# A change to a kernel

A Trainium2 kernel in Tile. Each change is traced through the code before it is run; then its result is given, and at the end why.

## The inputs

From the reference program:

~~~python
kernel_name = 'mk_adj_preln_d2_adj_512_3f3451'
def setup_inputs(seed: int = 0):
    np.random.seed(seed)
    _w = jnp.asarray
    def _rec_inputs():
        import jax
        import jax.numpy as jnp
        _gk = jax.random.key(seed)
        x = -0.0002928 + 1 * jax.random.normal(jax.random.fold_in(_gk, 1), (32, 512, 512), jnp.float32)
        _a = jax.random.bernoulli(jax.random.fold_in(_gk, 2), 0.0078125, (512, 512))
        _af = _a.astype(jnp.float32)
        adj = _af
        return x, adj
    x, adj = _rec_inputs()
    def _L0_gnn_setup():
        import jax, jax.numpy as jnp
        import numpy as np
        B, N, D, H = (4, 2048, 512, 8)
        HD = D // H
        key = jax.random.key(seed)
        ks = jax.random.split(key, 10)
        x = jax.random.normal(ks[0], (B, N, D), dtype=jnp.float32)
        adj = (jax.random.uniform(ks[1], (N, N)) < 0.1).astype(jnp.float32)
        s = 1.0 / np.sqrt(D)
        Wq = jax.random.normal(ks[2], (D, D), dtype=jnp.float32) * s
        Wk = jax.random.normal(ks[3], (D, D), dtype=jnp.float32) * s
        Wv = jax.random.normal(ks[4], (D, D), dtype=jnp.float32) * s
        Wo = jax.random.normal(ks[5], (D, D), dtype=jnp.float32) * s
        bq = jnp.zeros((D,), jnp.float32)
        bk = jnp.zeros((D,), jnp.float32)
        bv = jnp.zeros((D,), jnp.float32)
        bo = jnp.zeros((D,), jnp.float32)
        return {'x': x, 'adj': adj, 'Wq': Wq, 'bq': bq, 'Wk': Wk, 'bk': bk, 'Wv': Wv, 'bv': bv, 'Wo': Wo, 'bo': bo}
    _L0_gnn_all = _L0_gnn_setup()
    _L0_gnn_in = {k: v for k, v in _L0_gnn_all.items() if k in ('Wq', 'bq', 'Wk', 'bk', 'Wv', 'bv', 'Wo', 'bo', )}
    del _L0_gnn_all
    def _L1_gnn_setup():
        import jax, jax.numpy as jnp
        import numpy as np
        ALPHA = 0.2
        key = jax.random.key(seed)
        k0, k1, k2, k3 = jax.random.split(key, 4)
        B, N, C, F = (64, 1024, 512, 512)
        x = jax.random.normal(k0, (B, N, C), dtype=jnp.float32)
        W = jax.random.normal(k1, (C, F), dtype=jnp.float32) * (1.414 / np.sqrt(C + F))
        a = jax.random.normal(k2, (2 * F, 1), dtype=jnp.float32) * (1.414 / np.sqrt(2 * F + 1))
        beta = jnp.ones((1,), dtype=jnp.float32)
        mask = (jax.random.uniform(k3, (N, N)) < 0.3).astype(jnp.float32)
        return {'x': x, 'W': W, 'a': a, 'beta': beta, 'mask': mask}
    _L1_gnn_all = _L1_gnn_setup()
    _L1_gnn_in = {k: v for k, v in _L1_gnn_all.items() if k in ('W', 'a', 'beta', )}
    del _L1_gnn_all
    return {
        "x": x,
        "adj": adj,
        "L0_gnn_Wq": _L0_gnn_in["Wq"],
        "L0_gnn_bq": _L0_gnn_in["bq"],
        "L0_gnn_Wk": _L0_gnn_in["Wk"],
        "L0_gnn_bk": _L0_gnn_in["bk"],
        "L0_gnn_Wv": _L0_gnn_in["Wv"],
        "L0_gnn_bv": _L0_gnn_in["bv"],
        "L0_gnn_Wo": _L0_gnn_in["Wo"],
        "L0_gnn_bo": _L0_gnn_in["bo"],
        "L1_gnn_W": _L1_gnn_in["W"],
        "L1_gnn_a": _L1_gnn_in["a"],
        "L1_gnn_beta": _L1_gnn_in["beta"],
    }
~~~

## The kernel

This version passes the check below. Parts that the changes do not touch are left out, as marked.

~~~python
from contextlib import ExitStack
import concourse.bass as bass
import concourse.tile as tile
from concourse import mybir
from concourse.bass import ts
from concourse.masks import make_identity
from concourse._compat import with_exitstack
F32 = mybir.dt.float32
BF16 = mybir.dt.bfloat16
I32 = mybir.dt.int32
AF = mybir.ActivationFunctionType
ALU = mybir.AluOpType
AX = mybir.AxisListType
BY_HAND = {mybir.EngineType.PE, mybir.EngineType.DVE}
P = 128
HD = 64
NEG = -1e9
EPS = 1e-5
ALPHA = 0.2
BIG = 3.0e38
VS = 2.0 ** 60
RMAX = 2.0 ** 60
H = 256
A11, A12, NA22, S1, S2, S3, S4 = range(7)
def product(nc, out, lhsT, rhs, start=True, stop=True, onto=False):
    for s in range(0, out.shape[0], HD):
        nc.tensor.matmul(
            out[s : s + HD], lhsT[:, s : s + HD], rhs, start=start, stop=stop, skip_group_check=onto
        )
def bcast_rows(ap, n):
    return bass.AP(tensor=ap.tensor, offset=ap.offset, ap=[[0, P], [1, n]])
# ... lines 32 to 49 left out
):
    nc = tc.nc
    B, N, D = x.shape
    T = N // P
    C = D // P
    NP = D // P
    const = ctx.enter_context(tc.tile_pool(name="const", bufs=1))
    def ctile(shape, name, dt=F32):
        return const.tile(shape, dt, name=name, tag=name)
    wq, wk, wv, wo = (ctile([P, 7, 2, H], n) for n in ("wq", "wk", "wv", "wo"))
    w1 = ctile([P, C, D], "w1")
    bq_c, bk_c, bv_c = ctile([P, C], "bq_c"), ctile([P, C], "bk_c"), ctile([P, C], "bv_c")
    for dst, src in ((bq_c, bq), (bk_c, bk), (bv_c, bv)):
# ... lines 63 to 68 left out
    ident = ctile([P, P], "ident")
    make_identity(nc, ident)
    ones = ctile([P, P], "ones")
    nc.gpsimd.memset(ones, 1.0)
    mhalf = ctile([P, T], "mhalf")
    nc.gpsimd.memset(mhalf, -0.5)
    adjT = ctile([P, T, N], "adjT", BF16)
    nmT = ctile([P, T, N], "nmT", BF16)
    edge8 = ctile([P, N], "edge8")
    wa1_r, wa2_r = ctile([P, D], "wa1_r"), ctile([P, D], "wa2_r")
    c_row = ctile([P, D], "c_row")
    fin = ctile([P, T, 2], "fin")
    dmax = ctile([P, 2, T], "dmax")
    rsum = ctile([P, B, NP], "rsum")
    bad = ctile([P, T], "bad")
    flag = ctile([1, 1], "flag", I32)
    def row_diag(work, col, name):
        dg = work.tile([P, T, P], F32, name="dg" + name, tag="dg", bufs=1)
        nc.vector.tensor_tensor(
            dg, ident.unsqueeze(1).to_broadcast([P, T, P]),
            col.unsqueeze(2).to_broadcast([P, T, P]), op=ALU.mult,
        )
        return dg
    def row_bcast(psum, dg, name):
        p = psum.tile([P, N], F32, name="pb" + name, tag="pd")
        product(nc, p, ones, dg.rearrange("p t n -> p (t n)"), start=True, stop=True)
        return p
    nc.vector.memset(fin, 0.0)
    nc.vector.memset(dmax, 0.0)
    fast = ExitStack()
    work = fast.enter_context(tc.tile_pool(name="work", bufs=2))
    psum = fast.enter_context(tc.tile_pool(name="psum", bufs=1, space=bass.MemoryType.PSUM))
    def wtile(shape, name, tag, bufs, dt=F32):
        return work.tile(shape, dt, name=name, tag=tag, bufs=bufs)
    clock = {"pe": 0.0, "dve": 0.0}
    spare = []
    def pe(us):
        clock["pe"] += us
        while True:
            for i, (key, ready, cost, fn) in enumerate(spare):
                if max(clock["dve"], ready) + cost <= clock["pe"] + 0.4:
                    spare.pop(i)
                    clock["dve"] = max(clock["dve"], ready) + cost
                    fn()
                    break
            else:
                return
    def dve(us):
        clock["dve"] = max(clock["dve"], clock["pe"]) + us
    def later(key, wait, cost, fn):
        spare.append((key, max(clock["dve"], clock["pe"]) + wait, cost, fn))
    def need(key):
        while any(k == key for k, *_ in spare):
            i = next(i for i, (k, *_) in enumerate(spare) if k == key)
            _, ready, cost, fn = spare.pop(i)
            clock["dve"] = max(clock["dve"], ready) + cost
            fn()
    adj_sb = []
    def load_adj():
        for t in range(T):
            r = wtile([P, N], f"adj_{t}", "at", 4)
            nc.sync.dma_start(r, adj[ts(t, P), :])
            adj_sb.append(r)
    def edges():
        e0 = wtile([P, T], "e0", "e0", 1)
        for t in range(T):
            nc.vector.tensor_reduce(e0[:, t : t + 1], adj_sb[t], axis=AX.X, op=ALU.max)
        nc.vector.tensor_scalar(e0, e0, 0.0, 1.0, op0=ALU.is_equal, op1=ALU.mult)
        pe0 = row_bcast(psum, row_diag(work, e0, "e0"), "e0")
        nc.vector.tensor_scalar(edge8, pe0, -(HD ** -0.5), HD ** -0.5, op0=ALU.mult, op1=ALU.add)
    def masks():
        for k in range(T):
            p = psum.tile([P, N], F32, name=f"pa_{k}", tag="x")
            for t in range(T):
                nc.tensor.transpose(p[:, ts(t, P)], adj_sb[t][:, ts(k, P)], ident)
            nc.scalar.copy(adjT[:, k, :], p)
            m = wtile([P, N], f"m_{k}", "y", 3)
            nc.vector.tensor_scalar(m, edge8, -(HD ** 0.5), 1.0, op0=ALU.mult, op1=ALU.add)
            nc.vector.tensor_tensor(m, p, m, op=ALU.max)
            nc.vector.tensor_scalar(nmT[:, k, :], m, -NEG, NEG, op0=ALU.mult, op1=ALU.add)
        for t in range(T):
            sq = wtile([P, N], f"sq_{t}", "y", 3)
            nc.vector.scalar_tensor_tensor(sq, adj_sb[t], -1.0, adj_sb[t], op0=ALU.add, op1=ALU.mult)
            nc.vector.tensor_reduce(
                bad[:, t : t + 1], sq, axis=AX.X, op=ALU.max, apply_absolute_value=True
            )
    def load_blocks(w, ap, name):
        a21 = wtile([P, 2, H], f"a21_{name}", "hn", 4)
        for dst, r, c in ((w[:, A11], 0, 0), (w[:, NA22], 1, 1), (a21, 0, 1), (w[:, A12], 1, 0)):
            nc.scalar.dma_start(dst, ap[ts(r, H), ts(c, H)].rearrange("(c p) f -> p c f", p=P))
        return a21
    def combine(eng, w, a21, scale=None):
        if scale is not None:
            for t in (w[:, A11], w[:, A12], w[:, NA22], a21):
                eng.tensor_scalar(t, t, scale, 1.0, op0=ALU.mult, op1=ALU.mult)
        eng.tensor_tensor(w[:, S1], a21, w[:, NA22], op=ALU.add)
        eng.tensor_tensor(w[:, S2], w[:, S1], w[:, A11], op=ALU.subtract)
        eng.tensor_tensor(w[:, S3], w[:, A11], a21, op=ALU.subtract)
        eng.tensor_tensor(w[:, S4], w[:, A12], w[:, S2], op=ALU.subtract)
        eng.tensor_scalar(w[:, NA22], w[:, NA22], -1.0, 1.0, op0=ALU.mult, op1=ALU.mult)
    def value_row(a21):
        nc.gpsimd.dma_start(c_row, bcast_rows(bo, D))
        p = psum.tile([P, D], F32, name="pc", tag="x")
        for c in range(C):
            r = wtile([P, P], f"bvr_{c}", "y", 3)
            nc.vector.tensor_copy(r, bv_c[:, c : c + 1].to_broadcast([P, P]))
            for o, blocks in enumerate(((wo[:, A11], wo[:, A12]), (a21, wo[:, NA22]))):
                product(
                    nc, p[:, ts(o, H)], r, blocks[c // 2][:, c % 2, :],
                    start=c == 0 and o == 0, stop=c == C - 1 and o == 1,
                )
        nc.vector.tensor_add(c_row, c_row, p)
    def row_constants():
        wa = wtile([P, 2, C], "wa", "wa", 1)
        for g in range(2):
            ar = wtile([P, D], f"a_{g}", "at", 4)
            nc.gpsimd.dma_start(ar, bass.AP(tensor=a.tensor, offset=a.offset + g * D, ap=[[0, P], [1, D]]))
            for c in range(C):
                scr = wtile([P, D], f"scr_{g}_{c}", "y", 3)
                nc.vector.tensor_tensor_reduce(
                    scr, w1[:, c, :], ar, 1.0, 0.0,
                    op0=ALU.mult, op1=ALU.add, accum_out=wa[:, g, c : c + 1],
                )
        for g, dst in ((0, wa1_r), (1, wa2_r)):
            p = row_bcast(psum, row_diag(work, wa[:, g, :], f"wa{g}"), f"wa{g}")
            nc.scalar.copy(dst, p)
    def stats(src, t, u, mv, rstd):
        st = wtile([P, 6], f"st_{u}_{t}", "st", 4)
        nc.vector.bn_stats(st, src)
        nc.vector.bn_aggr(mv, st)
        nc.vector.tensor_scalar_add(rstd, mv[:, 1:2], EPS)
        nc.gpsimd.tensor_tensor(rstd, rstd, mhalf[:, 0:1], op=ALU.pow)
    def load(b):
        xs = []
        for t in range(T):
            r = wtile([P, D], f"x_{b}_{t}", "x", 4)
            nc.sync.dma_start(r, x[b, ts(t, P), :])
            xs.append(r)
        return xs
    def norm0(b, xs):
        def first(t):
            mv = wtile([P, 2], f"mv0_{b}_{t}", "mv0", 4)
            rstd = wtile([P, 1], f"rs0_{b}_{t}", "rs0", 4)
            stats(xs[t], t, f"a{b}", mv, rstd)
            later(("x", b), 1.2, 0.55, lambda: second(t, mv, rstd))
        def second(t, mv, rstd):
            nc.vector.tensor_scalar(
                xs[t], xs[t], mv[:, 0:1], rstd, op0=ALU.subtract, op1=ALU.mult
            )
        for t in range(T):
            later(("x", b), 6.0, 1.0, lambda t=t: first(t))
    def pair(b, name, p, tag, bufs):
        return wtile([P, 2, N], f"{name}_{b}_{p}", tag, bufs)
    def block(pairs, k):
        i, j = divmod(k, 2)
        return pairs[i][:, :, ts(j, H)]
    def combos(b, name, pairs, tag):
        b11, b12, b21, b22 = (block(pairs, k) for k in range(4))
        t2, t3, t4 = (wtile([P, 2, H], f"{name}{i}_{b}", tag, 3) for i in (2, 3, 4))
        nc.gpsimd.tensor_tensor(t3, b22, b12, op=ALU.subtract)
        nc.gpsimd.tensor_tensor(b12, b12, b11, op=ALU.subtract)
        nc.gpsimd.tensor_tensor(t2, b22, b12, op=ALU.subtract)
        nc.gpsimd.tensor_tensor(t4, t2, b21, op=ALU.subtract)
        return {"b11": b11, "b21": b21, "b22": b22, "t1": b12, "t2": t2, "t3": t3, "t4": t4}
    def turn(b, st):
        xs = st["x"]
        need(("x", b))
        h = [pair(b, "hT", i, "hP", 2) for i in range(2)]
        def turned(p, c):
            for t in range(T):
                nc.tensor.transpose(p[:, ts(t, P)], xs[t][:, ts(c, P)], ident)
        p = psum.tile([P, 2, N], F32, name=f"pn0_{b}", tag="s")
        for c in range(2):
            turned(p[:, c, :], c)
            nc.scalar.activation(h[0][:, c, :], p[:, c, :], AF.Relu)
        p = psum.tile([P, N], F32, name=f"pn2_{b}", tag="x")
        turned(p, 2)
        nc.scalar.activation(h[1][:, 0, :], p, AF.Relu)
        p = psum.tile([P, 2, N], F32, name=f"pn3_{b}", tag="qz")
        turned(p[:, 0, :], 3)
        nc.scalar.activation(h[1][:, 1, :], p[:, 0, :], AF.Relu)
        pe(2.8)
        st["hT"] = combos(b, "tT", h, "tT")
    def seven(name, w, B, tokens, one, two):
        def times(p, a, bl, start, onto=False):
            for m in range(2):
                for c in range(2):
                    wb, hb = w[:, a, c, :], B[bl][:, c, :]
                    lhsT, rhs = (hb, wb) if tokens else (wb, hb)
                    product(
                        nc, p[:, ts(m, H)], lhsT[:, ts(m, P)], rhs,
                        start=start and m == 0 and c == 0, stop=m == 1 and c == 1, onto=onto,
                    )
            pe(1.73)
        def tile1(tag):
            return psum.tile([P, N], F32, name=f"{tag}_{name}", tag=tag)
        x_ = tile1("x")
        times(x_, A11, "b11", True)
        y_ = tile1("y")
        nc.scalar.copy(y_, x_)
        yield
        qz = psum.tile([P, 2, N], F32, name=f"qz_{name}", tag="qz")
        z_ = qz[:, 1, :]
        times(qz[:, 0, :], S1, "t1", True)
        q_ = wtile([P, N], f"q5_{name}", "q5", 1)
        nc.scalar.copy(q_, qz[:, 0, :])
        yield
        times(y_, S2, "t2", False, onto=True)
        nc.scalar.copy(z_, y_)
        yield
        times(x_, A12, "b21", False, onto=True)
        one(0, 0, x_)
        yield
        times(z_, S3, "t3", False, onto=True)
        two(1, 1, z_, q_)
        yield
        times(y_, S4, "b22", False, onto=True)
        two(0, 1, y_, q_)
        yield
        times(z_, NA22, "t4", False, onto=True)
        one(1, 0, z_)
    def halves(p):
        return p[:, 0:H], p[:, H:]
    def proj_q(b, st):
        q = st["qT"] = [wtile([P, N], f"qT_{b}_{f}", "qT", 4) for f in range(C)]
        def one(i, k, p):
            for m, ph in enumerate(halves(p)):
                f = 2 * i + m
                nc.vector.scalar_tensor_tensor(
                    q[f][:, ts(k, H)], ph, bq_c[:, f : f + 1], edge8[:, ts(k, H)],
                    op0=ALU.add, op1=ALU.mult,
                )
                dve(0.4)
        def two(i, k, p, r):
            for m, (ph, rh) in enumerate(zip(halves(p), halves(r))):
                f = 2 * i + m
                qh = q[f][:, ts(k, H)]
                nc.vector.scalar_tensor_tensor(
                    qh, ph, bq_c[:, f : f + 1], rh, op0=ALU.add, op1=ALU.add
                )
                dve(0.4)
                nc.gpsimd.tensor_tensor(qh, qh, edge8[:, ts(k, H)], op=ALU.mult)
        return seven(f"q{b}", wq, st["hT"], False, one, two)
    def proj_k(b, st):
        kT = st["kT"] = [wtile([P, N], f"kT_{b}_{f}", "kT", 5) for f in range(C)]
        def one(i, k, p):
            for m, ph in enumerate(halves(p)):
                f = 2 * i + m
                nc.scalar.activation(
                    kT[f][:, ts(k, H)], ph, AF.Identity, bias=bk_c[:, f : f + 1]
                )
        def two(i, k, p, r):
            for m, (ph, rh) in enumerate(zip(halves(p), halves(r))):
                f = 2 * i + m
                nc.vector.scalar_tensor_tensor(
                    kT[f][:, ts(k, H)], ph, bk_c[:, f : f + 1], rh, op0=ALU.add, op1=ALU.add
                )
                dve(0.4)
        return seven(f"k{b}", wk, st["hT"], False, one, two)
    def quarter(p):
        return p.rearrange("p (t f) -> p t f", t=2)
    def proj_v(b, st):
        v = st["v"] = [pair(b, "v", i, "vP", 2) for i in range(2)]
        def one(i, k, p):
            nc.scalar.copy(v[k][:, :, ts(i, H)], quarter(p))
        def two(i, k, p, r):
            nc.vector.tensor_tensor(v[k][:, :, ts(i, H)], quarter(p), quarter(r), op=ALU.add)
            dve(0.75)
        return seven(f"v{b}", wv, st["hT"], True, one, two)
    def scores(b, j, k, st, tag):
        p = psum.tile([P, 2, N], F32, name=f"ps_{b}_{j}_{k}", tag=tag)
        for s in range(2):
            rows = slice(s * HD, (s + 1) * HD)
            nc.tensor.matmul(
                p[:, s, :], st["kT"][j][rows, ts(k, P)], st["qT"][j][rows, :], start=True, stop=True
            )
        pe(1.25)
        e = wtile([P, 2, N], f"e_{b}_{j}_{k}", "e", 4)
        nc.vector.tensor_tensor(
            e, p, nmT[:, k, :].unsqueeze(1).to_broadcast([P, 2, N]), op=ALU.add
        )
        dve(1.14)
        nc.scalar.activation(e, e, AF.Exp)
        st["e"][j].append(e)
        if k == 1:
            st["es"][j] = wtile([P, 2, N], f"es_{b}_{j}", "es", 1)
        if k:
            one, es = (st["e"][j][0] if k == 1 else st["es"][j]), st["es"][j]
            for s in range(2):
                nc.gpsimd.tensor_tensor(es[:, s, :], one[:, s, :], e[:, s, :], op=ALU.add)
    def values(b, j, st, half):
        if half == 0:
            st["po"] = psum.tile([P, N], F32, name=f"po_{b}_{j}", tag="po")
        po, e, v = st["po"], st["e"][j], st["v"]
        for k in (0, 1) if half == 0 else (2, 3):
            for s in range(2):
                nc.tensor.matmul(
                    po[s * HD : (s + 1) * HD, :],
                    v[k // 2][:, k % 2, (2 * j + s) * HD : (2 * j + s + 1) * HD],
                    e[k][:, s, :], start=k == 0, stop=k == T - 1,
                )
        pe(1.72)
        if half == 1:
            finish(b, j, st)
    def finish(b, j, st):
        for n in range(b - 1, b + 1):
            need(("at", n))
        pd = psum.tile([P, N], F32, name=f"pd_{b}_{j}", tag="pd")
        for s in range(2):
            nc.tensor.matmul(
                pd[s * HD : (s + 1) * HD, :], ones[:, :HD], st["es"][j][:, s, :], start=True, stop=True
            )
        pe(0.86)
        if j % 2 == 0:
            st["o"].append(pair(b, "oT", j // 2, "oP", 3))
        o = st["o"][j // 2][:, j % 2, :]
        nc.scalar.copy(o, st["po"])
        rd = wtile([P, N], f"rd_{b}_{j}", "rd", 1)
        nc.vector.reciprocal(rd, pd)
        dve(3.3)
        junk = wtile([P, N], f"rj_{b}_{j}", "rj", 1, BF16)
        nc.scalar.activation(junk, rd, AF.Copy, accum_out=rsum[:, b, j : j + 1])
        nc.gpsimd.tensor_tensor(o, o, rd, op=ALU.mult)
        if j == NP - 1:
            st["oT"] = combos(b, "uT", st["o"], "uT")
    def residual(b, st):
        st["x1"] = []
        for i in range(2):
            r = pair(b, "x1", i, "x1", 2)
            nc.sync.dma_start(r, x[b, ts(i, H), :].rearrange("(t p) f -> p t f", p=P))
            for t in range(2):
                nc.gpsimd.tensor_tensor(r[:, t, :], r[:, t, :], c_row, op=ALU.add)
            st["x1"].append(r)
    def out_proj(b, st):
        x1 = st["x1"]
        st["mv"] = wtile([P, T, 2], f"mv1_{b}", "mv1", 2)
        st["s12"] = wtile([P, 2, T], f"s12_{b}", "s12", 2)
        st["hn"] = [None] * T
        def add(i, k, p):
            r = x1[k][:, :, ts(i, H)]
            nc.vector.scalar_tensor_tensor(r, quarter(p), 1.0 / VS, r, op0=ALU.mult, op1=ALU.add)
            dve(0.75)
        def one(i, k, p):
            add(i, k, p)
            if i == 1:
                norm1(b, st, (0, 1))
        def two(i, k, p, r):
            add(i, k, p)
            add(i, k, r)
            if i == 0:
                norm1(b, st, (2, 3))
        return seven(f"w{b}", wo, st["oT"], True, one, two)
    def norm1(b, st, rows):
        key = ("hn", b)
        def first(t):
            x1, mv = st["x1"][t // 2][:, t % 2, :], st["mv"][:, t, :]
            rstd = wtile([P, 1], f"rs1_{b}_{t}", "rs1", 4)
            stats(x1, t, f"b{b}", mv, rstd)
            later(key, 1.2, 0.16, lambda: second(t, x1, mv, rstd))
        def second(t, x1, mv, rstd):
            nb = wtile([P, 1], f"nb_{b}_{t}", "nb", 2)
            nc.vector.scalar_tensor_tensor(nb, mv[:, 0:1], -1.0, rstd, op0=ALU.mult, op1=ALU.mult)
            hn = wtile([P, D], f"hn_{b}_{t}", "hn", 4)
            nc.scalar.activation(hn, x1, AF.Relu, bias=nb, scale=rstd)
            st["hn"][t] = hn
            for g, r in ((0, wa1_r), (1, wa2_r)):
                later(key, 1.8, 0.75, lambda g=g, r=r: third(t, g, r))
        def third(t, g, r):
            scr = wtile([P, D], f"scr_{b}_{t}_{g}", "y", 3)
            nc.vector.tensor_tensor_reduce(
                scr, st["hn"][t], r, 1.0, 0.0, op0=ALU.mult, op1=ALU.add,
                accum_out=st["s12"][:, g, t : t + 1],
            )
        for t in rows:
            later(key, 0.0, 1.0, lambda t=t: first(t))
    def logits(b, st):
        need(("hn", b))
        s12 = st["s12"]
        dg = row_diag(work, s12[:, 0, :], f"s1_{b}")
        dve(0.65)
        def rest(k):
            z = wtile([P, N], f"at_{b}_{k}", "at", 4)
            nc.vector.scalar_tensor_tensor(
                z, st["ps1"], s12[:, 1, k : k + 1], adjT[:, k, :], op0=ALU.add, op1=ALU.mult
            )
            nc.vector.scalar_tensor_tensor(z, z, ALPHA, z, op0=ALU.mult, op1=ALU.max)
            nc.scalar.activation(z, z, AF.Exp)
            st["at"].append(z)
            if k == 1:
                st["as"] = wtile([P, N], f"as_{b}", "as", 1)
                nc.gpsimd.tensor_tensor(st["as"], st["at"][0], z, op=ALU.add)
            elif k > 1:
                nc.gpsimd.tensor_tensor(st["as"], st["as"], z, op=ALU.add)
        def spread():
            st["ps1"] = row_bcast(psum, dg, f"s1_{b}")
            pe(0.86)
            for k in range(T):
                later(("at", b), 0.3, 1.35, lambda k=k: rest(k))
        return spread
    def diagonal(b, st):
        need(("at", b))
        pd = psum.tile([P, T, HD], F32, name=f"pe_{b}", tag="x")
        for t in range(T):
            product(nc, pd[:, t, :], st["as"][:, ts(t, P)], ones[:, :HD], start=True, stop=True)
        pe(0.25)
        bd = wtile([P, T], f"bd_{b}", "bd", 2)
        nc.vector.tensor_scalar(bd, pd[:, :, 0], beta_b, 1.0, op0=ALU.mult, op1=ALU.mult)
        rd = wtile([P, T], f"rd1_{b}", "rd1", 2)
        nc.vector.reciprocal(rd, pd[:, :, 0])
        st["rd1"] = rd
        for k in range(T):
            d = st["at"][k][:, ts(k, P)]
            nc.vector.scalar_tensor_tensor(d, ident, bd[:, k : k + 1], d, op0=ALU.mult, op1=ALU.add)
        dve(2.0)
        nc.vector.scalar_tensor_tensor(fin, st["mv"], 0.0, fin, op0=ALU.mult, op1=ALU.add)
        nc.vector.tensor_tensor(dmax[:, 0, :], dmax[:, 0, :], pd[:, :, 0], op=ALU.max)
        nc.vector.tensor_tensor(dmax[:, 1, :], dmax[:, 1, :], rd, op=ALU.max)
    def gather(b, c, st):
        p = psum.tile([P, N], F32, name=f"pg_{b}_{c}", tag="xy"[c % 2])
        for k in range(T):
            product(
                nc, p, st["hn"][k][:, ts(c, P)], st["at"][k], start=k == 0, stop=k == T - 1
            )
        pe(3.43)
        if c % 2 == 0:
            st["g"].append(pair(b, "gT", c // 2, "hP", 2))
        g = st["g"][c // 2][:, c % 2, :]
        nc.scalar.copy(g, p)
        st["gT"].append(g)
    def final(b, t, st):
        p = psum.tile([P, D], F32, name=f"py_{b}_{t}", tag="xy"[t % 2])
        for c in range(C):
            product(
                nc, p, st["gT"][c][:, ts(t, P)], w1[:, c, :], start=c == 0, stop=c == C - 1
            )
        pe(3.43)
        r = st["rd1"][:, t : t + 1]
        y = wtile([P, D], f"y_{b}_{t}", "y", 3)
        nc.scalar.activation(y, p, AF.Exp, scale=r)
        nc.vector.tensor_scalar(y, y, 1.0, -1.0, op0=ALU.min, op1=ALU.add)
        nc.vector.scalar_tensor_tensor(y, p, r, y, op0=ALU.mult, op1=ALU.max)
        dve(1.9)
        nc.gpsimd.tensor_tensor(y, y, st["x1"][t // 2][:, t % 2, :], op=ALU.add)
        nc.sync.dma_start(out[b, ts(t, P), :], y)
    states = {}
    def new_state(b):
        states[b] = {
            "x": load(b), "e": [[] for _ in range(NP)], "es": {}, "o": [], "at": [], "g": [], "gT": [],
        }
    def unit(b, n, tags=("qz", "s")):
        s = states.get(b)
        j, second = divmod(n, 2)
        if s is not None:
            for k in range(2):
                scores(b, j, 2 * second + k, s, tags[k])
        if second:
            values(b, j, s, 0)
        elif j:
            values(b, j - 1, s, 1)
        elif b - 1 in states:
            values(b - 1, NP - 1, states[b - 1], 1)
    def step(b):
        cur, nxt = states.get(b), states.get(b + 1)
        prev, old = states.get(b - 1), states.get(b - 2)
        todo = list(range(8)) if cur is not None else [0] if prev is not None else []
        def att(n=1, tags=("s", "qz")):
            for _ in range(n):
                if todo:
                    unit(b, todo.pop(0), tags)
        def strassen(pieces, n=1, between=None, early=None):
            for i, _ in enumerate(pieces):
                if i == 0:
                    if early:
                        early()
                    att(n, ("qz", "s"))
                if i == 4 and between:
                    between()
        if cur is not None:
            strassen(proj_v(b, cur), between=old and (lambda: diagonal(b - 2, old)))
        else:
            att()
            if old is not None:
                diagonal(b - 2, old)
        if prev is not None:
            residual(b - 1, prev)
        att()
        if old is not None:
            for c in range(C):
                if c == 2:
                    att()
                gather(b - 2, c, old)
            att()
            for t in range(T):
                if t == 2:
                    att()
                final(b - 2, t, old)
        elif cur is not None:
            att()
        if nxt is not None:
            turn(b + 1, nxt)
        if b == 0:
            att(3)
        if b == 1:
            att(1)
        if prev is not None:
            strassen(out_proj(b - 1, prev))
            if b == 1:
                att(1)
        if b + 2 < B:
            new_state(b + 2)
            norm0(b + 2, states[b + 2]["x"])
        if nxt is not None:
            strassen(proj_k(b + 1, nxt))
        spread = logits(b - 1, prev) if prev is not None else None
        if nxt is not None:
            strassen(proj_q(b + 1, nxt), early=spread)
        elif spread:
            spread()
        att(8)
        if b == B:
            judge()
        states.pop(b - 2, None)
    def judge():
        ok = wtile([P, T, 6], "ok", "ok", 1)
        nc.vector.tensor_scalar(ok[:, :, 0:2], fin, 0.0, 1.0, op0=ALU.is_equal, op1=ALU.mult)
        nc.vector.tensor_scalar(
            ok[:, :, 2:4], dmax.rearrange("p g t -> p t g"), RMAX, 1.0, op0=ALU.is_le, op1=ALU.mult
        )
        nc.vector.tensor_scalar(ok[:, :, 4], bad, 0.0, 1.0, op0=ALU.is_equal, op1=ALU.mult)
        rm = wtile([P, NP], "rm", "rm", 1)
        nc.vector.tensor_reduce(rm, rsum.rearrange("p b j -> p j b"), axis=AX.X, op=ALU.max)
        nc.vector.tensor_scalar(ok[:, :, 5], rm, RMAX, 1.0, op0=ALU.is_le, op1=ALU.mult)
        okm = wtile([P, 1], "okm", "okm", 1)
        nc.vector.tensor_reduce(okm, ok, axis=AX.XY, op=ALU.min)
        p = psum.tile([1, 1], F32, name="pok", tag="s")
        nc.tensor.matmul(p, okm, ones[:, 0:1], start=True, stop=True)
        nc.vector.tensor_scalar(flag, p, P - 0.5, 1.0, op0=ALU.is_lt, op1=ALU.mult)
    with tc.manual_schedule(engines=BY_HAND):
# ... lines 607 to 609 left out
        load_adj()
        av = load_blocks(wv, Wv, "v")
        ao = load_blocks(wo, Wo, "o")
        nc.scalar.dma_start(w1, W.rearrange("(c p) f -> p c f", p=P))
        y_ = psum.tile([P, N], F32, name="y_first", tag="y")
        qz = psum.tile([P, 2, N], F32, name="qz_first", tag="qz")
        for p in (y_, qz[:, 0, :], qz[:, 1, :]):
            for t in range(T):
                product(nc, p[:, ts(t, P)], ones, ident, start=t == 0, stop=t == T - 1)
        norm0(0, states[0]["x"])
        combine(nc.vector, wk, ak)
        turn(0, states[0])
        edges()
        combine(nc.gpsimd, wq, aq)
        for _ in proj_k(0, states[0]):
            pass
        if B > 1:
            new_state(1)
            norm0(1, states[1]["x"])
        masks()
        for _ in proj_q(0, states[0]):
            pass
        combine(nc.gpsimd, wv, av, VS)
        value_row(ao)
        combine(nc.gpsimd, wo, ao)
        row_constants()
        for b in range(B + 2):
            step(b)
    fast.close()
    again = nc.values_load(flag[0:1, 0:1], min_val=0, max_val=1,
                           skip_runtime_bounds_check_because="a comparison")
    with tc.If(again > 0):
        general_path(
            tc, x, adj, out, beta_b, ident, mhalf,
            ((wq, Wq), (wk, Wk), (wv, Wv), (wo, Wo)), w1, (bq_c, bk_c), (bv, bo, a),
        )
def general_path(tc, x, adj, out, beta_b, ident, mhalf, weights, w1, cols, rows):
    nc = tc.nc
    B, N, D = x.shape
    T = N // P
    C = D // P
# ... lines 651 to 655 left out
    wq, wk, wv, wo = plain
    bq_c, bk_c = cols
    with ExitStack() as ctx:
        work = ctx.enter_context(tc.tile_pool(name="gwork", bufs=1))
        psum = ctx.enter_context(tc.tile_pool(name="gpsum", bufs=1, space=bass.MemoryType.PSUM))
        def wt(shape, name):
            return work.tile(shape, F32, name="g_" + name, tag="g_" + name)
        def pt(shape, name):
            return psum.tile(shape, F32, name="g_" + name, tag="g_p" + name[:2])
# ... lines 665 to 671 left out
        wa, wa2 = wt([P, 2, C], "wa"), wt([P, C, P], "wa2")
        scr = wt([P, D], "scr")
# ... lines 674 to 683 left out
        xt, xn, hT = wt([P, T, D], "x"), wt([P, T, D], "xn"), wt([P, C, N], "hT")
        qT, kT, v = wt([P, C, N], "qT"), wt([P, C, N], "kT"), wt([P, T, D], "v")
        pr, prT, oT = wt([P, T, N], "pr"), wt([P, T, N], "prT"), wt([P, C, N], "oT")
        mv, rstd, st = wt([P, T, 2], "mv"), wt([P, T], "rstd"), wt([P, 6], "st")
        mx, den, s1 = wt([P, T], "mx"), wt([P, T], "den"), wt([P, T], "s1")
        def norm_relu_T():
            for t in range(T):
                nc.vector.bn_stats(st, xt[:, t, :])
                nc.vector.bn_aggr(mv[:, t, :], st)
            nc.vector.tensor_scalar_add(rstd, mv[:, :, 1], EPS)
            nc.gpsimd.tensor_tensor(rstd, rstd, mhalf, op=ALU.pow)
            for t in range(T):
                nc.vector.tensor_scalar(
                    xn[:, t, :], xt[:, t, :], mv[:, t, 0:1], rstd[:, t : t + 1],
                    op0=ALU.subtract, op1=ALU.mult,
                )
            turned(xn, hT, AF.Relu)
        def turned(src, dst, func):
            for k in range(T):
                p = pt([P, N], "tr")
                for t in range(T):
                    nc.tensor.transpose(p[:, ts(t, P)], src[:, t, ts(k, P)], ident)
                nc.scalar.activation(dst[:, k, :], p, func)
        def tok(lhs, w, t):
            p = pt([P, D], "mm")
            for c in range(C):
                nc.tensor.matmul(p, lhs[:, c, ts(t, P)], w[:, c, :], start=c == 0, stop=c == C - 1)
            return p
# ... lines 712 to 797 left out
_INS = [
# ... lines 799 to 801 left out
_OUTS = [((32, 512, 512), "float32")]
def kernel(**inputs):
# ... lines 804 to 810 left out
    for name in _INS:
        a = _np.ascontiguousarray(inputs[name])
        arrays[f"in_{name}_dram"] = a
        args.append(nc.dram_tensor(f"in_{name}_dram", a.shape, _mybir.dt.from_np(a.dtype), kind="ExternalInput").ap())
    for i, (shape, dtype) in enumerate(_OUTS):
        dt = _mybir.dt.from_np(_np.dtype(dtype))
        args.append(nc.dram_tensor(f"out_{i}_dram", shape, dt, kind="ExternalOutput").ap())
# ... lines 818 to 823 left out
~~~

## The check

Each version is built for the chip and then run in the instruction-level simulator with its race detector on. The run must end, and the outputs must be finite and agree with the reference within bounds. A version can fail by a data race, a semaphore race, a deadlock, NaN or inf, wrong values, a read of memory that it has not written, or a refusal by the build. The simulator fills memory that was never written with NaN and refuses most reads of bytes that still belong to an earlier tile. Tile gives a tile its slot at its first write; tiles of one tag take their slots in the order in which the code first writes them, while other ready work may be reordered; a deadlock over slots is found when the kernel is built. The race detector takes semaphore waits and drains, with what follows from them, as order. Queue order serves between TensorE's matmuls and transposes, except in the row-tile case below; on another engine it does not order a compute instruction's write after an earlier compute instruction's read, whatever the distance. It also counts as data races, when nothing orders them, two engines on one PSUM bank and 32-partition quadrant, reads included; two matmuls from different row tiles of one tiling mode into one bank and quadrant; and two Pool instructions in which different Q7 cores both read or both write the same 16 partitions, the cores being counted from each operand's start partition. A wait on an engine's compute instruction covers its earlier compute instructions. Most reads of SBUF or PSUM bytes last written under another tensor's name are refused, padding included.

## Change 1, to the kernel above

~~~diff
--- before.py
+++ after.py
@@ -82,17 +82,11 @@
     rsum = ctile([P, B, NP], "rsum")
     bad = ctile([P, T], "bad")
     flag = ctile([1, 1], "flag", I32)
-    def row_diag(work, col, name):
-        dg = work.tile([P, T, P], F32, name="dg" + name, tag="dg", bufs=1)
-        nc.vector.tensor_tensor(
-            dg, ident.unsqueeze(1).to_broadcast([P, T, P]),
-            col.unsqueeze(2).to_broadcast([P, T, P]), op=ALU.mult,
-        )
-        return dg
-    def row_bcast(psum, dg, name):
-        p = psum.tile([P, N], F32, name="pb" + name, tag="pd")
-        product(nc, p, ones, dg.rearrange("p t n -> p (t n)"), start=True, stop=True)
-        return p
+    dram = ctx.enter_context(tc.tile_pool(name="dram", bufs=2, space=bass.MemoryType.DRAM))
+    def as_row(dst, col, name):
+        d = dram.tile([N], F32, name=f"row_{name}", tag="row")
+        nc.sync.dma_start(d.rearrange("(t p) -> p t", p=P), col, allow_slow_non_contiguous=True)
+        nc.sync.dma_start(dst, d.unsqueeze(0).to_broadcast([P, N]))
     nc.vector.memset(fin, 0.0)
     nc.vector.memset(dmax, 0.0)
     fast = ExitStack()
@@ -133,25 +127,29 @@
         e0 = wtile([P, T], "e0", "e0", 1)
         for t in range(T):
             nc.vector.tensor_reduce(e0[:, t : t + 1], adj_sb[t], axis=AX.X, op=ALU.max)
-        nc.vector.tensor_scalar(e0, e0, 0.0, 1.0, op0=ALU.is_equal, op1=ALU.mult)
-        pe0 = row_bcast(psum, row_diag(work, e0, "e0"), "e0")
-        nc.vector.tensor_scalar(edge8, pe0, -(HD ** -0.5), HD ** -0.5, op0=ALU.mult, op1=ALU.add)
+        nc.vector.tensor_scalar(e0, e0, 0.0, HD ** -0.5, op0=ALU.not_equal, op1=ALU.mult)
+        as_row(edge8, e0, "e0")
     def masks():
-        for k in range(T):
-            p = psum.tile([P, N], F32, name=f"pa_{k}", tag="x")
+        for k, tag in enumerate(("x", "po", "pd", "s")):
+            p = psum.tile([P, N], F32, name=f"pa_{k}", tag=tag)
             for t in range(T):
                 nc.tensor.transpose(p[:, ts(t, P)], adj_sb[t][:, ts(k, P)], ident)
             nc.scalar.copy(adjT[:, k, :], p)
+        def mask(k):
             m = wtile([P, N], f"m_{k}", "y", 3)
             nc.vector.tensor_scalar(m, edge8, -(HD ** 0.5), 1.0, op0=ALU.mult, op1=ALU.add)
-            nc.vector.tensor_tensor(m, p, m, op=ALU.max)
+            nc.vector.tensor_tensor(m, adjT[:, k, :], m, op=ALU.max)
             nc.vector.tensor_scalar(nmT[:, k, :], m, -NEG, NEG, op0=ALU.mult, op1=ALU.add)
-        for t in range(T):
+        def other(t):
             sq = wtile([P, N], f"sq_{t}", "y", 3)
             nc.vector.scalar_tensor_tensor(sq, adj_sb[t], -1.0, adj_sb[t], op0=ALU.add, op1=ALU.mult)
             nc.vector.tensor_reduce(
                 bad[:, t : t + 1], sq, axis=AX.X, op=ALU.max, apply_absolute_value=True
             )
+        for k in range(T):
+            later("nm", 1.0, 1.9, lambda k=k: mask(k))
+        for t in range(T):
+            later("bad", 1.0, 1.4, lambda t=t: other(t))
     def load_blocks(w, ap, name):
         a21 = wtile([P, 2, H], f"a21_{name}", "hn", 4)
         for dst, r, c in ((w[:, A11], 0, 0), (w[:, NA22], 1, 1), (a21, 0, 1), (w[:, A12], 1, 0)):
@@ -178,20 +176,22 @@
                     start=c == 0 and o == 0, stop=c == C - 1 and o == 1,
                 )
         nc.vector.tensor_add(c_row, c_row, p)
+        combine(nc.gpsimd, wo, ao)
     def row_constants():
         wa = wtile([P, 2, C], "wa", "wa", 1)
+        def dot(g, c, ar):
+            scr = wtile([P, D], f"scr_{g}_{c}", "y", 3)
+            nc.vector.tensor_tensor_reduce(
+                scr, w1[:, c, :], ar, 1.0, 0.0,
+                op0=ALU.mult, op1=ALU.add, accum_out=wa[:, g, c : c + 1],
+            )
+            if c == C - 1:
+                as_row((wa1_r, wa2_r)[g], wa[:, g, :], f"wa{g}")
         for g in range(2):
-            ar = wtile([P, D], f"a_{g}", "at", 4)
+            ar = wtile([P, D], f"a_{g}", "s1", 1)
             nc.gpsimd.dma_start(ar, bass.AP(tensor=a.tensor, offset=a.offset + g * D, ap=[[0, P], [1, D]]))
             for c in range(C):
-                scr = wtile([P, D], f"scr_{g}_{c}", "y", 3)
-                nc.vector.tensor_tensor_reduce(
-                    scr, w1[:, c, :], ar, 1.0, 0.0,
-                    op0=ALU.mult, op1=ALU.add, accum_out=wa[:, g, c : c + 1],
-                )
-        for g, dst in ((0, wa1_r), (1, wa2_r)):
-            p = row_bcast(psum, row_diag(work, wa[:, g, :], f"wa{g}"), f"wa{g}")
-            nc.scalar.copy(dst, p)
+                later("wa", 4.0, 0.75, lambda g=g, c=c, ar=ar: dot(g, c, ar))
     def stats(src, t, u, mv, rstd):
         st = wtile([P, 6], f"st_{u}_{t}", "st", 4)
         nc.vector.bn_stats(st, src)
@@ -222,9 +222,9 @@
     def block(pairs, k):
         i, j = divmod(k, 2)
         return pairs[i][:, :, ts(j, H)]
-    def combos(b, name, pairs, tag):
+    def combos(b, name, pairs):
         b11, b12, b21, b22 = (block(pairs, k) for k in range(4))
-        t2, t3, t4 = (wtile([P, 2, H], f"{name}{i}_{b}", tag, 3) for i in (2, 3, 4))
+        t2, t3, t4 = (wtile([P, 2, H], f"{name}{i}_{b}", "T", 5) for i in (2, 3, 4))
         nc.gpsimd.tensor_tensor(t3, b22, b12, op=ALU.subtract)
         nc.gpsimd.tensor_tensor(b12, b12, b11, op=ALU.subtract)
         nc.gpsimd.tensor_tensor(t2, b22, b12, op=ALU.subtract)
@@ -237,18 +237,16 @@
         def turned(p, c):
             for t in range(T):
                 nc.tensor.transpose(p[:, ts(t, P)], xs[t][:, ts(c, P)], ident)
+        for c, tag in ((2, "po"), (3, "x")):
+            p = psum.tile([P, N], F32, name=f"pn{c}_{b}", tag=tag)
+            turned(p, c)
+            nc.scalar.activation(h[1][:, c - 2, :], p, AF.Relu)
         p = psum.tile([P, 2, N], F32, name=f"pn0_{b}", tag="s")
         for c in range(2):
             turned(p[:, c, :], c)
-            nc.scalar.activation(h[0][:, c, :], p[:, c, :], AF.Relu)
-        p = psum.tile([P, N], F32, name=f"pn2_{b}", tag="x")
-        turned(p, 2)
-        nc.scalar.activation(h[1][:, 0, :], p, AF.Relu)
-        p = psum.tile([P, 2, N], F32, name=f"pn3_{b}", tag="qz")
-        turned(p[:, 0, :], 3)
-        nc.scalar.activation(h[1][:, 1, :], p[:, 0, :], AF.Relu)
-        pe(2.8)
-        st["hT"] = combos(b, "tT", h, "tT")
+        nc.scalar.activation(h[0], p, AF.Relu)
+        pe(2.4)
+        st["hT"] = combos(b, "tT", h)
     def seven(name, w, B, tokens, one, two):
         def times(p, a, bl, start, onto=False):
             for m in range(2):
@@ -310,7 +308,7 @@
                 nc.gpsimd.tensor_tensor(qh, qh, edge8[:, ts(k, H)], op=ALU.mult)
         return seven(f"q{b}", wq, st["hT"], False, one, two)
     def proj_k(b, st):
-        kT = st["kT"] = [wtile([P, N], f"kT_{b}_{f}", "kT", 5) for f in range(C)]
+        kT = st["kT"] = [wtile([P, N], f"kT_{b}_{f}", "kT", 4) for f in range(C)]
         def one(i, k, p):
             for m, ph in enumerate(halves(p)):
                 f = 2 * i + m
@@ -336,18 +334,27 @@
             dve(0.75)
         return seven(f"v{b}", wv, st["hT"], True, one, two)
     def scores(b, j, k, st, tag):
-        p = psum.tile([P, 2, N], F32, name=f"ps_{b}_{j}_{k}", tag=tag)
+        if tag == "xy":
+            ps = [psum.tile([P, N], F32, name=f"ps{s}_{b}_{j}_{k}", tag=tag[s]) for s in range(2)]
+        else:
+            p = psum.tile([P, 2, N], F32, name=f"ps_{b}_{j}_{k}", tag=tag)
+            ps = [p[:, s, :] for s in range(2)]
         for s in range(2):
             rows = slice(s * HD, (s + 1) * HD)
             nc.tensor.matmul(
-                p[:, s, :], st["kT"][j][rows, ts(k, P)], st["qT"][j][rows, :], start=True, stop=True
-            )
-        pe(1.25)
+                ps[s], st["kT"][j][rows, ts(k, P)], st["qT"][j][rows, :], start=True, stop=True
+            )
+        pe(0.87)
         e = wtile([P, 2, N], f"e_{b}_{j}_{k}", "e", 4)
-        nc.vector.tensor_tensor(
-            e, p, nmT[:, k, :].unsqueeze(1).to_broadcast([P, 2, N]), op=ALU.add
-        )
-        dve(1.14)
+        if tag == "xy":
+            for s in range(2):
+                nc.vector.tensor_tensor(e[:, s, :], ps[s], nmT[:, k, :], op=ALU.add)
+            dve(1.38)
+        else:
+            nc.vector.tensor_tensor(
+                e, p, nmT[:, k, :].unsqueeze(1).to_broadcast([P, 2, N]), op=ALU.add
+            )
+            dve(1.2)
         nc.scalar.activation(e, e, AF.Exp)
         st["e"][j].append(e)
         if k == 1:
@@ -356,45 +363,39 @@
             one, es = (st["e"][j][0] if k == 1 else st["es"][j]), st["es"][j]
             for s in range(2):
                 nc.gpsimd.tensor_tensor(es[:, s, :], one[:, s, :], e[:, s, :], op=ALU.add)
-    def values(b, j, st, half):
-        if half == 0:
-            st["po"] = psum.tile([P, N], F32, name=f"po_{b}_{j}", tag="po")
-        po, e, v = st["po"], st["e"][j], st["v"]
-        for k in (0, 1) if half == 0 else (2, 3):
+    def values(b, j, st):
+        po = st["po"] = psum.tile([P, N], F32, name=f"po_{b}_{j}", tag="po")
+        e, v = st["e"][j], st["v"]
+        for k in range(T):
             for s in range(2):
                 nc.tensor.matmul(
                     po[s * HD : (s + 1) * HD, :],
                     v[k // 2][:, k % 2, (2 * j + s) * HD : (2 * j + s + 1) * HD],
                     e[k][:, s, :], start=k == 0, stop=k == T - 1,
                 )
-        pe(1.72)
-        if half == 1:
-            finish(b, j, st)
-    def finish(b, j, st):
-        for n in range(b - 1, b + 1):
-            need(("at", n))
-        pd = psum.tile([P, N], F32, name=f"pd_{b}_{j}", tag="pd")
+        pd = st["pd"] = psum.tile([P, N], F32, name=f"pd_{b}_{j}", tag="pd")
         for s in range(2):
             nc.tensor.matmul(
                 pd[s * HD : (s + 1) * HD, :], ones[:, :HD], st["es"][j][:, s, :], start=True, stop=True
             )
-        pe(0.86)
+        pe(4.5)
         if j % 2 == 0:
-            st["o"].append(pair(b, "oT", j // 2, "oP", 3))
+            st["o"].append(pair(b, "oT", j // 2, "oP", 4))
+        nc.scalar.copy(st["o"][j // 2][:, j % 2, :], po)
+    def finish(b, j, st):
         o = st["o"][j // 2][:, j % 2, :]
-        nc.scalar.copy(o, st["po"])
         rd = wtile([P, N], f"rd_{b}_{j}", "rd", 1)
-        nc.vector.reciprocal(rd, pd)
+        nc.vector.reciprocal(rd, st["pd"])
         dve(3.3)
         junk = wtile([P, N], f"rj_{b}_{j}", "rj", 1, BF16)
         nc.scalar.activation(junk, rd, AF.Copy, accum_out=rsum[:, b, j : j + 1])
         nc.gpsimd.tensor_tensor(o, o, rd, op=ALU.mult)
         if j == NP - 1:
-            st["oT"] = combos(b, "uT", st["o"], "uT")
-    def residual(b, st):
+            st["oT"] = combos(b, "uT", st["o"])
+    def residual(b, st, tag="x1", bufs=2):
         st["x1"] = []
         for i in range(2):
-            r = pair(b, "x1", i, "x1", 2)
+            r = pair(b, "x1", i, tag, bufs)
             nc.sync.dma_start(r, x[b, ts(i, H), :].rearrange("(t p) f -> p t f", p=P))
             for t in range(2):
                 nc.gpsimd.tensor_tensor(r[:, t, :], r[:, t, :], c_row, op=ALU.add)
@@ -439,17 +440,19 @@
                 scr, st["hn"][t], r, 1.0, 0.0, op0=ALU.mult, op1=ALU.add,
                 accum_out=st["s12"][:, g, t : t + 1],
             )
+            st["dots"] += 1
+            if st["dots"] == 2 * T:
+                logits(b, st)
         for t in rows:
             later(key, 0.0, 1.0, lambda t=t: first(t))
     def logits(b, st):
-        need(("hn", b))
         s12 = st["s12"]
-        dg = row_diag(work, s12[:, 0, :], f"s1_{b}")
-        dve(0.65)
+        row = wtile([P, N], f"s1_{b}", "s1", 1)
+        as_row(row, s12[:, 0, :], f"s1_{b}")
         def rest(k):
             z = wtile([P, N], f"at_{b}_{k}", "at", 4)
             nc.vector.scalar_tensor_tensor(
-                z, st["ps1"], s12[:, 1, k : k + 1], adjT[:, k, :], op0=ALU.add, op1=ALU.mult
+                z, row, s12[:, 1, k : k + 1], adjT[:, k, :], op0=ALU.add, op1=ALU.mult
             )
             nc.vector.scalar_tensor_tensor(z, z, ALPHA, z, op0=ALU.mult, op1=ALU.max)
             nc.scalar.activation(z, z, AF.Exp)
@@ -459,13 +462,10 @@
                 nc.gpsimd.tensor_tensor(st["as"], st["at"][0], z, op=ALU.add)
             elif k > 1:
                 nc.gpsimd.tensor_tensor(st["as"], st["as"], z, op=ALU.add)
-        def spread():
-            st["ps1"] = row_bcast(psum, dg, f"s1_{b}")
-            pe(0.86)
-            for k in range(T):
-                later(("at", b), 0.3, 1.35, lambda k=k: rest(k))
-        return spread
+        for k in range(T):
+            later(("at", b), 5.0, 1.45, lambda k=k: rest(k))
     def diagonal(b, st):
+        need(("hn", b))
         need(("at", b))
         pd = psum.tile([P, T, HD], F32, name=f"pe_{b}", tag="x")
         for t in range(T):
@@ -514,78 +514,57 @@
     def new_state(b):
         states[b] = {
             "x": load(b), "e": [[] for _ in range(NP)], "es": {}, "o": [], "at": [], "g": [], "gT": [],
+            "dots": 0,
         }
-    def unit(b, n, tags=("qz", "s")):
+        norm0(b, states[b]["x"])
+    def unit(b, j):
         s = states.get(b)
-        j, second = divmod(n, 2)
-        if s is not None:
-            for k in range(2):
-                scores(b, j, 2 * second + k, s, tags[k])
-        if second:
-            values(b, j, s, 0)
-        elif j:
-            values(b, j - 1, s, 1)
-        elif b - 1 in states:
-            values(b - 1, NP - 1, states[b - 1], 1)
+        done = (b, j - 1) if j else (b - 1, NP - 1)
+        if done[0] in states:
+            values(*done, states[done[0]])
+        if s is not None and j < NP:
+            for k, tag in enumerate(("s", "xy", "qz", "s")):
+                scores(b, j, k, s, tag)
+        if done[0] in states:
+            finish(*done, states[done[0]])
     def step(b):
         cur, nxt = states.get(b), states.get(b + 1)
         prev, old = states.get(b - 1), states.get(b - 2)
-        todo = list(range(8)) if cur is not None else [0] if prev is not None else []
-        def att(n=1, tags=("s", "qz")):
-            for _ in range(n):
-                if todo:
-                    unit(b, todo.pop(0), tags)
-        def strassen(pieces, n=1, between=None, early=None):
-            for i, _ in enumerate(pieces):
-                if i == 0:
-                    if early:
-                        early()
-                    att(n, ("qz", "s"))
-                if i == 4 and between:
-                    between()
-        if cur is not None:
-            strassen(proj_v(b, cur), between=old and (lambda: diagonal(b - 2, old)))
-        else:
-            att()
-            if old is not None:
-                diagonal(b - 2, old)
-        if prev is not None:
-            residual(b - 1, prev)
-        att()
-        if old is not None:
+        def run(pieces):
+            for _ in pieces:
+                pass
+        def V():
+            run(proj_v(b, cur))
+        def G():
             for c in range(C):
-                if c == 2:
-                    att()
                 gather(b - 2, c, old)
-            att()
-            for t in range(T):
-                if t == 2:
-                    att()
+        def Y():
+            for t in range(T):
                 final(b - 2, t, old)
-        elif cur is not None:
-            att()
-        if nxt is not None:
+        def turned():
             turn(b + 1, nxt)
+            if b + 2 < B:
+                new_state(b + 2)
+        def W():
+            residual(b - 1, prev, *(("e", 4) if b == B else ()))
+            run(out_proj(b - 1, prev))
+        parts = {
+            "V": V, "D": lambda: diagonal(b - 2, old), "G": G, "Y": Y, "N": turned, "W": W,
+            "K": lambda: run(proj_k(b + 1, nxt)), "Q": lambda: run(proj_q(b + 1, nxt)),
+            "c": lambda: value_row(ao), "r": row_constants,
+        }
+        order = {
+            0: "0V1cNr2K3Q", 1: "0V1N2W3KQ", B - 1: "0VD1G2YW3", B: "0DGWY", B + 1: "DGY",
+        }.get(b, "0VD1G2YN3WKQ")
+        for part in order:
+            if part.isdigit():
+                unit(b, int(part))
+            else:
+                parts[part]()
         if b == 0:
-            att(3)
-        if b == 1:
-            att(1)
-        if prev is not None:
-            strassen(out_proj(b - 1, prev))
-            if b == 1:
-                att(1)
-        if b + 2 < B:
-            new_state(b + 2)
-            norm0(b + 2, states[b + 2]["x"])
-        if nxt is not None:
-            strassen(proj_k(b + 1, nxt))
-        spread = logits(b - 1, prev) if prev is not None else None
-        if nxt is not None:
-            strassen(proj_q(b + 1, nxt), early=spread)
-        elif spread:
-            spread()
-        att(8)
-        if b == B:
+            need("nm")
+            need("bad")
+        if b == B + 1:
             judge()
         states.pop(b - 2, None)
     def judge():
@@ -616,23 +595,19 @@
         for p in (y_, qz[:, 0, :], qz[:, 1, :]):
             for t in range(T):
                 product(nc, p[:, ts(t, P)], ones, ident, start=t == 0, stop=t == T - 1)
-        norm0(0, states[0]["x"])
+        need(("x", 0))
         combine(nc.vector, wk, ak)
         turn(0, states[0])
         edges()
         combine(nc.gpsimd, wq, aq)
         for _ in proj_k(0, states[0]):
             pass
-        if B > 1:
-            new_state(1)
-            norm0(1, states[1]["x"])
+        new_state(1)
         masks()
+        combine(nc.gpsimd, wv, av, VS)
         for _ in proj_q(0, states[0]):
             pass
-        combine(nc.gpsimd, wv, av, VS)
-        value_row(ao)
-        combine(nc.gpsimd, wo, ao)
-        row_constants()
+        need("nm")
         for b in range(B + 2):
             step(b)
     fast.close()
~~~

### Trace

1. Hunks in order.
   - `row_diag`/`row_bcast` give way to `as_row` through DRAM tag `row` (`bufs=2`).
   - `edges` scales `e0` by `HD ** -0.5` with `not_equal` and sends it to `edge8`.
   - `masks` spreads its transposes over PSUM tags x, po, pd, s. Its mask and `bad` work becomes `later`.
   - `value_row` gains `combine(wo)`. `row_constants` defers its dots, with `ar` in tag `s1`, 1 slot.
   - `combos` uses one tag `T`, 5 slots (was 3+3).
   - `turn` uses po, x, s. `kT` goes from 5 slots to 4. `scores` may use `xy`.
   - `values` is whole and `finish` separate. `oP` is 4. `residual` may use tag `e`.
   - `logits` fires on the eighth dot, with `row` in `s1`.
   - `unit`/`step` become an order string per batch, and the start-up is reordered.

2. `as_row`. Does the broadcast read precede the store? The store writes `d` and the load reads `d`, both on `nc.sync`. The Trainium skill's page on DMA says one queue does not order two DMAs; the completion semaphore does. `d` is a pool tile, so the read-after-write on it is tracked and gets a wait. `(t p) -> p t` puts element t*128+p at partition p, column t. That matches the old diagonal layout, where column t*128+n took `col[n, t]`. All 512 elements are written before the read. The acceptance of `allow_slow_non_contiguous` cannot be settled from the printed lines.

3. `edge8` values. The old code gave `HD^-0.5 * (1 - (max==0))`; the new gives `HD^-0.5 * (max != 0)`. These are the same number, 0 or 0.125. `mask` then reads `adjT` in bf16 in place of `p`; adj is 0 or 1, exact in bf16. Its maximum with `1 - 8*edge8` is unchanged.

4. PSUM banks: x 1, y 1, qz 2, s 2, po 1, pd 1, total 8. No new tag appears, and `xy` scores use one bank from each of x and y. `activation(h[0], p)` spans the two banks of `s`, both written by the eight transposes before it. The space closes at 16 KiB per partition.

5. `s1`, one slot: `a_0`, `a_1`, then the `s1_b` rows. `a_1`'s DMA needs the four g=0 dots finished. All eight spare entries carry the same `ready` and cost, and `pe` and `need` take the first match, so g=0 goes before g=1. `s1_0` comes after W in step 1. Entries still queued under `wa` would matter there, but the third stage reads `wa1_r` later and the older entries have earlier `ready` and stand earlier in `spare`. This place shows no cycle.

6. Tag `T`, 5 slots. hT(0) takes 0, 1, 2. At N of step 0, hT(1) writes t3, t2 into 3, 4, and t4 into the slot of hT(0).t3, free after V(0), which stands earlier in `"0V1cNr2K3Q"`. In a middle step, uT(b-1).t4 is the sixth tile and waits for V(b)'s read of t3. That write is on gpsimd, outside `BY_HAND = {PE, DVE}`, and PE needs it only at W. hT(b+1).t4 then waits for uT(b-1).t3, read in W; K, which needs hT(b+1).t4, stands after W. Five slots suffice in that order.

7. `hP`, 2 slots. The middle order is V, G, Y, N: hT(b) is last read in V, gT is filled in G and read in Y, and hT(b+1) is written in N. Each pair is free in time. `oP`: oT(b-1) two and oT(b) two, four slots, which fit. `es`, one slot: the `pd` matmuls read it in `values(j)` before `scores(j+1)` writes the next. `e`, 4 slots: `values` reads all four before four new ones.

8. `kT`, now 4 slots. Each batch makes four tiles, f = 0..3, all read by `scores(b, j, ...)` with f = j. Does K(b+1) ever write before the last read of kT(b, 3)? The middle order `"0VD1G2YN3WKQ"` puts unit 3 before K, and b=1, `"0V1N2W3KQ"`, likewise. Step 0 is `"0V1cNr2K3Q"`: K(1) stands before unit 3.

9. Step 0 by hand. After `proj_k(0)`, kT_0_0 to kT_0_3 fill slots 0 to 3. Units 0, 1, 2 issue `scores(0, j)` for j = 0, 1, 2, so three slots become free. kT_0_3 is still to be read by the eight matmuls of `scores(0, 3, k)` in unit 3. No fifth slot exists.

10. `proj_k(1)` through `seven`:
   - `one(0, 0, x_)` on ScalarE first writes kT_1_0 and kT_1_1, taking two free slots.
   - `two(1, 1, z_, q_)` has f = 2, then f = 3. On VectorE, `scalar_tensor_tensor(kT[f][:, ts(k, H)], ph, ...)` writes kT_1_2 into the third free slot.
   - The next VectorE instruction first writes kT_1_3 and needs the slot of kT_0_3.

   That slot is released only when the TensorE matmuls of `scores(0, 3, ...)` have run.

11. Can TensorE reach those matmuls? Its order is fixed by `tc.manual_schedule(engines=BY_HAND)`. After the S3 product comes S4 on `y_`, then `times(z_, NA22, "t4", False, onto=True)`, which writes `z_`, the bank that the stuck VectorE instruction must still read as `ph` (`halves(p)`, m = 1). TensorE waits for VectorE's read. VectorE waits for a slot held by kT_0_3. kT_0_3 waits for unit 3's scores, behind `times(z_, NA22)` on TensorE. The cycle is closed.

12. Could some freedom open it? VectorE is also in `BY_HAND`, so the stuck write cannot be passed over. Even if NA22 could run, unit 3's `values(0, 2)` and scores still stand behind it on TensorE. No other tag supplies a `kT` slot. The passing version had five slots, which gave kT_1_3 a place beside kT_0_3 while its last score unit ran inside `proj_q`. The change cut that margin and kept one step, b = 0, where it is needed.

13. Remaining places. `residual` at b = B uses tag `e`, 4 slots of [P, 2, N]. Unit 0 there only runs `values` and `finish` for batch B-1, so the e slots are free by then. `judge` moves to B + 1, after the last `diagonal`, so `fin` and `dmax` are complete.

14. Forecast. The slot cycle in step 0's K is certain on every schedule, because TensorE and VectorE keep the written order, and it is found when the kernel is built. The unconfirmed argument in `as_row` is the only competitor, and nothing printed speaks against it. A deadlock over the `kT` slots is expected.

Verdict before the run: it deadlocks (chance of passing: 4 in 100).

### Result

The version deadlocked.

~~~text
DeadlockException: Deadlock detected!
Tile x1_1_0_2153 (needed by I-2154, InstDMACopy from kernel.py::399) is waiting for a slot of tag 'x1' of pool 'work' (bufs=2); all of that tag's slots are held by x1_0_0_1313, x1_0_1_1317.
Tile a_1_731 (needed by I-732, InstDMACopy from kernel.py::192) is waiting for a slot of tag 's1' of pool 'work' (bufs=1); all of that tag's slots are held by a_0_729.
Tile x_3_0_1254 (needed by I-1255, InstDMACopy from kernel.py::205) is waiting for a slot of tag 'x' of pool 'work' (bufs=4); all of that tag's slots are held by x_2_0_720, x_2_1_722, x_2_2_724, x_2_3_726.
Tile kT_1_3_787 (needed by I-859, InstTensorScalarPtr from kernel.py::321) is waiting for a slot of tag 'kT' of pool 'work' (bufs=4); all of that tag's slots are held by kT_0_3_251, kT_1_0_784, kT_1_1_785, kT_1_2_786.
If the tiles on a line above must be live at the same time, raise bufs= for their tag or give some of them another tag.
  line 793, in kernel: with _tile.TileContext(nc) as tc:
~~~

## Trying a fix

Steps 8 to 11 of the trace found this fault. In the message, kT_1_3_787, needed by I-859 at line 321, waits for a slot; kT_0_3_251 and kT_1_0_784 to kT_1_2_786 hold the 4 slots. Moving K behind unit 3 in step 0's order string frees all four and keeps `bufs` at 4.

~~~diff
--- before.py
+++ after.py
@@ -555,5 +555,5 @@
         }
         order = {
-            0: "0V1cNr2K3Q", 1: "0V1N2W3KQ", B - 1: "0VD1G2YW3", B: "0DGWY", B + 1: "DGY",
+            0: "0V1cNr23KQ", 1: "0V1N2W3KQ", B - 1: "0VD1G2YW3", B: "0DGWY", B + 1: "DGY",
         }.get(b, "0VD1G2YN3WKQ")
         for part in order:
~~~

Unit 3's scores, the last reads of kT_0_3, now precede every write of batch 1's kT, as in all later steps, so four slots suffice. The move adds no memory. The lines for x1, a_1 and x_3_0 look like work held up behind the same stop: for x1 and x_3_0 the releases stand ahead in order. What remains is a second fault hidden by the first, in the DRAM rows of `as_row` or in the deferred dots. Chance of passing: 85 in 100.

The patched version passed the check.

The run confirms that, with unit 3 ahead of K in step 0, the version builds and agrees with the reference in the simulator; the patched version was not run on a chip. It does not separate that order from the other hunks, none of which is proven alone. The patch cures the fault and keeps `kT` at 4. It gives up K's products between units 2 and 3 of step 0. No other printed order needs mending.

## Why change 1 failed

The rule comes from the stated check: a tile takes its slot at its first write, and a slot is free only once its old tile's last use is past. Before the change, the fifth `kT` slot let `kT_1_3` be written while the last unit that reads `kT_0_3` was still to come. With four slots, the order string has to supply that guarantee.

On a chip. The build stops while the instructions are being ordered, so no program exists and nothing reaches a chip.

The trace in hindsight. The trace's forecast of a deadlock was right, and steps 8 to 11 decided it. Recounted: scores for j = 3 are 4 × 2 = 8 matmuls, `two(1, 1, ...)` has f = 2 and 3, and in the old kernel the last of eight units did run inside `proj_q`.

Step 12's fallback is thin: standing behind NA22 would not alone block the scores. But the `xy` score also needs bank y, whose `two(0, 1, y_, q_)` read is queued behind I-859.

The patched version leaves `as_row` as it is and passed, which settles step 2's doubt about `allow_slow_non_contiguous`. It also leaves the slot counts of `s1`, `x1` and `x` alone, so the message's lines on them were consequences of the halt. The `s1` line does not contradict step 5.

Step 6 names the wrong tile as the first to free a `T` slot: `seven` reads t2 with S2 before it reads t3 with S3, so t2's slot comes free first, both in V and in W. Its conclusion that five slots suffice stands.

To carry over. When a change cuts a tag's slots or rewrites the issue order, check in every special-case order that the last use which must free a slot for a new tile stands neither behind that tile's first write nor behind anything that waits for it. Issuing every read of the old batch before the first write of the new one is enough with one batch's worth of slots, but it is more than the rule asks: `kT_1_0` to `kT_1_2` could be written before unit 3, and only `kT_1_3` could not.
